# A change to a kernel

A Trainium2 kernel in Tile for eight cores. Each change is traced through the code before it is run; then its result is given, and at the end why.

## The inputs

From the reference program:

~~~python
kernel_name = 'mk_seq_postln_d2_jaxref_r8_6c1e16'
~~~

The reference program's inputs, by name, type and shape, before any split over the cores:

~~~text
L0_attn_x: bfloat16 [4, 512, 512]
L0_attn_A_log: bfloat16 [512, 16]
L0_attn_D: bfloat16 [512]
L0_attn_x_proj_w: bfloat16 [48, 512]
L0_attn_dt_proj_w: bfloat16 [512, 16]
L0_attn_dt_proj_b: bfloat16 [512]
L0_ffn_router_w: bfloat16 [512, 16]
L0_ffn_router_b: bfloat16 [16]
L0_ffn_router_bias: bfloat16 [16]
L0_ffn_ew1: bfloat16 [16, 512, 128]
L0_ffn_eb1: bfloat16 [16, 128]
L0_ffn_ew2: bfloat16 [16, 512, 128]
L0_ffn_eb2: bfloat16 [16, 128]
L0_ffn_ew3: bfloat16 [16, 128, 512]
L0_ffn_eb3: bfloat16 [16, 512]
L0_ffn_sw1: bfloat16 [512, 256]
L0_ffn_sb1: bfloat16 [256]
L0_ffn_sw2: bfloat16 [512, 256]
L0_ffn_sb2: bfloat16 [256]
L0_ffn_sw3: bfloat16 [256, 512]
L0_ffn_sb3: bfloat16 [512]
L1_attn_w_q: bfloat16 [512, 512]
L1_attn_w_k: bfloat16 [512, 512]
L1_attn_w_v: bfloat16 [512, 512]
L1_attn_w_o: bfloat16 [512, 512]
L1_ffn_w1: bfloat16 [1792, 512]
L1_ffn_w1_scale: bfloat16 [14, 4]
L1_ffn_w3: bfloat16 [1792, 512]
L1_ffn_w3_scale: bfloat16 [14, 4]
L1_ffn_w2: bfloat16 [512, 1792]
L1_ffn_w2_scale: bfloat16 [4, 14]
~~~

## The kernel

This version passes the check below. Parts that the changes do not touch are left out, as marked.

~~~python
import ml_dtypes
import numpy as np
import concourse.bass as bass
from concourse import mybir
from concourse.libnrt import PhysicalAddress, get_dma_mask_from_physical, logical_to_physical_core_id
F = mybir.dt.float32
B = mybir.dt.bfloat16
H = mybir.dt.float16
AL = mybir.AluOpType
AF = mybir.ActivationFunctionType
AX = mybir.AxisListType
PSUM = bass.MemoryType.PSUM
ET = mybir.EngineType
AB = ("core_a", "core_b")
ALLC = ("core_a", "core_b", "hbm")
GROUPS = [list(range(8))]
def input_shard_spec():
    return {
        "L0_attn_x": (AB, None, None),
        "L0_attn_A_log": ("hbm", None),
        "L0_attn_D": ("hbm",),
        "L0_attn_dt_proj_w": ("hbm", None),
        "L0_attn_dt_proj_b": ("hbm",),
        "L1_attn_w_q": (ALLC, None),
        "L1_attn_w_k": (ALLC, None),
        "L1_attn_w_v": (AB, "hbm"),
        "L1_attn_w_o": (AB, "hbm"),
        "L1_ffn_w1": ("hbm", AB),
        "L1_ffn_w1_scale": ("hbm", AB),
        "L1_ffn_w3": ("hbm", AB),
        "L1_ffn_w3_scale": ("hbm", AB),
        "L1_ffn_w2": (AB, "hbm"),
        "L1_ffn_w2_scale": (AB, "hbm"),
    }
def _peer(arm, f):
    r = arm.logical % 8
    ph = logical_to_physical_core_id(arm.logical - r + f(r), arm.node_id_4)
    pa = PhysicalAddress.from_phys(ph, node_id=arm.node_id_4)
    return r, pa, get_dma_mask_from_physical(int(arm) % 128, ph)
def kernel(tc, ins, outs):
    nc = tc.nc
# ... lines 42 to 52 left out
    with ExitStack() as ctx:
        P = ctx.enter_context(tc.tile_pool(name="persist", bufs=1))
        def sb(shape, dt=B, name=None, pool=P, **kw):
            return pool.tile(shape, dt, name=name, **kw)
# ... lines 57 to 59 left out
        idHt = sb([128, 128], H, "idH")
        nc.gpsimd.tensor_copy(idHt[:], ident)
        idH = idHt[:]
        tie = cst[:, 128:144]
        selH = cst[:, 145:273]
        ones_col = cst[:, 273:274]
        iot = cst[0:1, 274:290]
        indc = sb([128, 1], F, "indc")
        nc.vector.tensor_copy(indc[:], cst[:, 144:145])
        pid_v = nc.vector.partition_id()
        hb_v = pid_v % 2
        S1cm = tc.tile_pool(name="s1", bufs=1)
# ... lines 72 to 118 left out
        for q in range(4):
            s = slice(q * 4, q * 4 + 4)
            nc.sync.dma_start(out=ew1[:, s], in_=ins["L0_ffn_ew1"][s].rearrange("e (p k) i -> p e k i", k=4))
            nc.sync.dma_start(out=ew2[:, s], in_=ins["L0_ffn_ew2"][s].rearrange("e (p k) i -> p e k i", k=4))
        for a in range(2):
            cs = slice(a * 128, a * 128 + 128)
            nc.sync.dma_start(out=ew1[:, 16 + a], in_=ins["L0_ffn_sw1"][:, cs].rearrange("(p k) i -> p k i", k=4))
            nc.sync.dma_start(out=ew2[:, 16 + a], in_=ins["L0_ffn_sw2"][:, cs].rearrange("(p k) i -> p k i", k=4))
        ones_row = sb([1, 128], B, "ones_row")
        nc.vector.memset(ones_row[:], 1.0)
        nhalf = sb([128, 2], F, "nhalf")
        nc.gpsimd.memset(nhalf[:], -0.5)
        payA = sb([128, 1024], B, "payA")
        payF = sb([128, 2688], B, "payF")
        agA = sb([128, 8, 1024], B, "agA")
        agF = sb([128, 8, 2688], B, "agF")
        rbuf = sb([128, 2, 256], H, "rbuf")
        x2r = sb([128, 2, 4, 128], H, "x2r")
        gat = [sb([128, 8, 512], B, "gat%d" % i) for i in range(2)]
        for g in gat:
            nc.vector.memset(g[:].rearrange("p r d -> p (r d)").bitcast(F), 0.0)
        cc = ctx.enter_context(
            tc.collective(replica_groups=GROUPS, shared_outs=[agA[:], agF[:], rbuf[:], x2r[:], gat[0][:], gat[1][:]], sems=7)
        )
        vb = sb([128, 4, 256], H, "vb")
        x1n = sb([128, 2, 512], H, "x1n")
        def ln_stats(pieces, name, eps=1e-5):
            st = sb([128, 2, 2, 6], F, name + "_st")
            mv = sb([128, 2, 2], F, name + "_mv")
            rs = sb([128, 2], F, name + "_rs")
            for i in range(len(pieces[0])):
                for tb, pcs in enumerate(pieces):
                    nc.vector.bn_stats(out=st[:, tb, i, :], in_=pcs[i])
            for tb, pcs in enumerate(pieces):
                nc.vector.bn_aggr(out=mv[:, tb, :], in_=st[:, tb, 0 : len(pcs), :].rearrange("p a b -> p (a b)"))
            nc.vector.tensor_scalar(out=rs[:], in0=mv[:, :, 1], scalar1=eps, scalar2=None, op0=AL.add)
            nc.gpsimd.tensor_tensor(out=rs[:], in0=rs[:], in1=nhalf[:], op=AL.pow)
            return mv, rs
        def layernorm(vs, dst, name):
            for tb, v in enumerate(vs):
                st = sb([128, 6], F, "%s_st%d" % (name, tb))
                mv = sb([128, 2], F, "%s_mv%d" % (name, tb))
                rs = sb([128, 1], F, "%s_rs%d" % (name, tb))
                nc.vector.bn_stats(out=st[:], in_=v)
                nc.vector.bn_aggr(out=mv[:], in_=st[:])
                nc.vector.tensor_scalar(out=rs[:], in0=mv[:, 1:2], scalar1=1e-5, scalar2=None, op0=AL.add)
                nc.gpsimd.tensor_tensor(out=rs[:], in0=rs[:], in1=nhalf[:, 0:1], op=AL.pow)
                nc.vector.tensor_scalar(out=dst[:, tb, :], in0=v, scalar1=mv[:, 0:1], scalar2=rs[:], op0=AL.subtract, op1=AL.mult)
        with tc.tile_pool(name="ps1", bufs=1, space=PSUM) as PP:
            def tp_tile():
                return PP.tile([128, 1024], B, name="tp", tag="tp", bufs=2)
            xT = sb([128, 4, 512], B, "xT", S1)
            for t in range(4):
                tp = tp_tile()
                for k in range(4):
                    nc.tensor.transpose(tp[:, k * 128 : (k + 1) * 128], xt[:, t, k * 128 : (k + 1) * 128], ident)
                (nc.vector.tensor_copy if t % 2 == 0 else nc.scalar.copy)(
                    out=xT[:, :, t * 128 : (t + 1) * 128], in_=tp[:, 0:512].rearrange("p (k t) -> p k t", k=4)
                )
# ... lines 178 to 187 left out
            xps = PP.tile([128, 2, 512], F, name="xps", tag="bc", bufs=2)
            for t in range(4):
                for k in range(4):
                    nc.tensor.matmul(
                        xps[0:48, 0, t * 128 : (t + 1) * 128], wxT[:, k, :], xT[:, k, t * 128 : (t + 1) * 128],
                        start=(t == 0 and k == 0), stop=(t == 3 and k == 3), skip_group_check=True,
                    )
            xhi = sb([48, 512], H, "xhi", S1)
# ... lines 196 to 198 left out
            dtps = PP.tile([128, 2, 512], F, name="dtps", tag="bc", bufs=2)
# ... lines 200 to 219 left out
            acc = PP.tile([128, 4, 256], F, name="acc", tag="acc")
# ... lines 221 to 232 left out
            def outer(n):
                hc = S1.tile([128, 2, 512], H, name="hc", tag="hc", bufs=3)
                (nc.gpsimd if n in POOLHC else nc.vector).tensor_tensor(
                    out=hc[:], in0=hs[n][:], in1=cs[n][:, 1:2, :].to_broadcast([128, 2, 512]), op=AL.mult
                )
                for t in range(4):
                    for b in range(2):
                        nc.tensor.matmul(
                            acc[:, t, b * 128 : (b + 1) * 128], hc[:, b, t * 128 : (t + 1) * 128], idH,
                            start=False, stop=(n == 15 and t % 2 == 1 and b == 1), skip_group_check=True,
                        )
            sch = ctx.enter_context(ExitStack())
            sch.enter_context(tc.manual_schedule(engines={ET.DVE, ET.Pool}))
            for n in range(16):
# ... lines 247 to 249 left out
                bc = PP.tile([128, 2, 512], F, name="bc", tag="bc", bufs=2)
# ... lines 251 to 253 left out
                bcs = S1.tile([128, 2, 512], H, name="bcs", tag="bcs", bufs=5)
# ... lines 255 to 259 left out
                dBx = S1.tile([128, 2, 512], H, name="dBx", tag="dBx", bufs=4)
                (nc.gpsimd if n else nc.vector).tensor_tensor(out=dBx[:], in0=u[:], in1=bcs[:, 0:1, :].to_broadcast([128, 2, 512]), op=AL.mult)
                h = S1.tile([128, 2, 512], H, name="h", tag="h", bufs=4)
# ... lines 263 to 287 left out
                if n == 5:
                    inc = cc.remote_dma_broadcast_einops(agA[:], payA[:], remote_sem=cc.sems[0], repeat="R p f -> S p R f")
                    cc.wait_inc(cc.sems[0], inc, acquire=[agA[:]])
            outer(15)
            for hf in range(2):
                (nc.scalar.copy if hf else nc.vector.tensor_copy)(out=vb[:, hf * 2 : hf * 2 + 2, :], in_=acc[:, hf * 2 : hf * 2 + 2, :])
            for arm in tc.SwitchCoreId([ET.Pool]):
                r, pa, mask = _peer(arm, lambda r: r ^ 1)
                o = 2 - 2 * (r % 2)
                cc.remote_dma(rbuf[:], vb[:, o : o + 2, :], remote_sem=cc.sems[1], pid=pa.pnc, routing_id=pa.rid, dma_engine_mask=mask)
            cc.wait_inc(cc.sems[1], bin(mask).count("1"), acquire=[rbuf[:]])
            own = [vb[:, bass.ds(hb_v * 2 + tb, 1), :].rearrange("p a c -> p (a c)") for tb in range(2)]
            mv, rs = ln_stats([[own[tb], rbuf[:, tb, :]] for tb in range(2)], "ln1", 1e-5 / 4096)
# ... lines 301 to 314 left out
        def transpose_x(PPool, xn, dst, strided, tag="tpx"):
            for tb in range(2):
                tp = PPool.tile([128, 4, 128], H, name="tpx", tag=tag, bufs=2)
                for k in range(4):
                    src = xn[:, tb, :].rearrange("t (p k) -> t p k", k=4)[:, :, k] if strided else xn[:, tb, k * 128 : (k + 1) * 128]
                    nc.tensor.transpose(tp[:, k, :], src, idH)
                (nc.vector.tensor_copy if tb else nc.scalar.copy)(out=dst[:, :, tb * 128 : (tb + 1) * 128], in_=tp[:])
        Q0 = ctx.enter_context(tc.tile_pool(name="q0", bufs=1))
        x2n = sb([128, 2, 512], H, "x2n", Q0)
        x2T = sb([128, 2, 4, 128], H, "x2T", Q0)
        x3n = sb([128, 2, 512], H, "x3n", Q0)
        qkp = sb([128, 8, 1024], B, "qkp", Q0)
        with tc.tile_pool(name="m", bufs=1) as M, tc.tile_pool(name="psm", bufs=1, space=PSUM) as PP:
# ... lines 328 to 333 left out
            lg = PP.tile([128, 2, 16], F, name="lg", tag="gb", bufs=2)
# ... lines 335 to 338 left out
            mx = sb([128, 2], F, "mx", M)
# ... lines 340 to 369 left out
            for tb in range(2):
# ... lines 371 to 375 left out
                tp = PP.tile([128, 4, 128], H, name="tpx", tag="tpx", bufs=2)
                nc.tensor.transpose(tp[0:16, 0, :], gate[:, tb, :], idH)
                nc.vector.tensor_copy(out=gT[0:16, tb * 128 : (tb + 1) * 128], in_=tp[0:16, 0, :])
            yps = [PP.tile([128, 512], F, name="y%d" % tb, tag="y%d" % tb) for tb in range(2)]
# ... lines 380 to 392 left out
            inc = cc.remote_dma_broadcast_einops(agF[:], payF[:], remote_sem=cc.sems[2], repeat="R p f -> S p R f")
            cc.wait_inc(cc.sems[2], inc, acquire=[agF[:]])
            sch2.close()
            cps = PP.tile([128, 2, 256], F, name="gb", tag="gb", bufs=2)
# ... lines 397 to 407 left out
            nc.vector.max(out=vals[:, 8:16], in_=key[:])
            nc.vector.tensor_scalar(out=key[:], in0=vals[:], scalar1=0.5, scalar2=32.0, op0=AL.is_ge, op1=AL.mult)
            nc.vector.tensor_tensor(out=ids[:, 0:16], in0=key[:], in1=vals[:], op=AL.subtract)
            nc.vector.reduce_sum(out=nus[:], in_=used[:], axis=AX.X)
            nc.vector.tensor_copy(out=ids[:, 16:17], in_=nus[:])
            WORK = [ET.PE, ET.Activation, ET.DVE]
            def load_ids(lo, hi, top):
                _, v = nc.values_load_multi_w_load_instructions(ids[0:1, lo:hi], engines=WORK, min_val=0, max_val=top, skip_runtime_bounds_check_because="sorted expert numbers and their count lie in range by construction")
                return v
            def expert(e, last=False):
                static = isinstance(e, int)
                hps = PP.tile([128, 2, 256], F, name="hps", tag="hps", bufs=2)
                for w, W in enumerate((ew1, ew2)):
                    for k in range(4):
                        lhs = W[:, e, k, :] if static else W[:, bass.ds(e, 1), k, :].rearrange("p a i -> p (a i)")
                        nc.tensor.matmul(hps[:, w, :], lhs, x1T[:, k, :], start=(w == 0 and k == 0), stop=(w == 1 and k == 3), skip_group_check=True)
                if static:
                    b1, b2 = bcol[:, 32 + e - 16 : 33 + e - 16], bcol[:, 34 + e - 16 : 35 + e - 16]
                    w3 = ew3[:, e, :]
                else:
                    b1, b2 = bcol[:, bass.ds(e, 1)], bcol[:, bass.ds(e + 16, 1)]
                    w3 = ew3[:, bass.ds(e, 1), :].rearrange("p a o -> p (a o)")
                s = M.tile([128, 256], F, name="s", tag="s", bufs=3)
                nc.scalar.activation(out=s[:], in_=hps[:, 0, :], func=AF.Silu, bias=b1)
                hg = M.tile([128, 256], B if static else F, name="hg", tag="hg%d" % static, bufs=4)
                nc.vector.scalar_tensor_tensor(out=hg[:], in0=hps[:, 1, :], scalar=b2, in1=s[:], op0=AL.add, op1=AL.mult)
                if not static:
                    gbs = PP.tile([128, 2, 256], F, name="gb", tag="gb", bufs=2)
                    nc.tensor.matmul(gbs[:, 0, :], idH[0:16, bass.ds(e, 1)].to_broadcast([16, 128]), gT[0:16, :], start=True, stop=True)
                    hg2 = M.tile([128, 256], B, name="hg2", tag="hg2", bufs=4)
                    nc.vector.tensor_tensor(out=hg2[:], in0=gbs[:, 0, :], in1=hg[:], op=AL.mult)
                    hg = hg2
                for tb in range(2):
                    nc.tensor.matmul(yps[tb][:], hg[:, tb * 128 : (tb + 1) * 128], w3, start=False, stop=last)
            expert(16)
            expert(17)
            (nused,) = load_ids(16, 17, 16)
            for e in load_ids(0, 6, 15):
                expert(e)
            with tc.If(nused > 6):
                for e in load_ids(6, 10, 15):
                    expert(e)
                with tc.If(nused > 10):
                    for e in load_ids(10, 16, 15):
                        expert(e)
            for tb in range(2):
                nc.tensor.matmul(yps[tb][:], gT[:, tb * 128 : (tb + 1) * 128], eb3x[:], start=False, stop=True)
            layernorm([yps[tb][:] for tb in range(2)], x2n, "ln2")
        agVO = agA[:].rearrange("p (m s2) f -> p m s2 f", s2=2)
        with tc.tile_pool(name="a", bufs=1) as A, tc.tile_pool(name="psa", bufs=1, space=PSUM) as PP:
            for tb in range(2):
                tp = PP.tile([128, 4, 128], H, name="tpx", tag="po", bufs=2)
                for k in range(4):
                    nc.tensor.transpose(tp[:, k, :], x2n[:, tb, k * 128 : (k + 1) * 128], idH)
                (nc.vector.tensor_copy if tb else nc.scalar.copy)(out=x2T[:, tb], in_=tp[:])
                for arm in tc.SwitchCoreId([ET.Pool]):
                    r, pa, mask = _peer(arm, lambda r: r ^ 1)
                    cc.remote_dma(
                        x2r[:, tb].rearrange("p k t -> p (k t)"), x2T[:, tb].rearrange("p k t -> p (k t)"), remote_sem=cc.sems[3 + 3 * tb],
                        pid=pa.pnc, routing_id=pa.rid, dma_engine_mask=mask,
                    )
                cc.wait_inc(cc.sems[3 + 3 * tb], bin(mask).count("1"), acquire=[x2r[:, tb]])
            Va = sb([128, 4, 32, 17], H, "Va", A)
            nc.gpsimd.memset(Va[:, :, :, 16:17], 1.0)
            at = sb([128, 2, 512], H, "at", A)
            aT = sb([128, 4, 256], H, "aT", A)
            shf = sb([128, 1], F, "shf", A)
            nc.gpsimd.memset(shf[:], 70.0)
            rcpall = sb([128, 8, 8], F, "rcpall", A)
            warm = sb([128, 1], F, "warm", A)
            Ks, Qp, Qa, pos, pts, sq = {}, {}, {}, {}, {}, {}
            def bank(tag="prj"):
                return PP.tile([128, 512], F, name="prj", tag=tag, bufs=2 if tag == "po" else 1)
            def proj_q(g, ps, act=False):
                for k in range(4):
                    nc.tensor.matmul(ps, qkp[:, g, k * 128 : (k + 1) * 128], x2T[:, :, k, :], start=(k == 0), stop=(k == 3))
                Qp[g] = A.tile([128, 256], H, name="Qp", tag="Qp", bufs=4)
                if act:
                    nc.scalar.mul(out=Qp[g][:], in_=ps, mul=0.25)
                else:
                    nc.vector.tensor_scalar(out=Qp[g][:], in0=ps, scalar1=0.25, scalar2=None, op0=AL.mult)
            def squares(g, act=False):
                sq[g] = A.tile([128, 768], B, name="sq", tag="sq", bufs=3)
                if act:
                    nc.scalar.activation(out=sq[g][:, 256:768], in_=Ks[g][:], func=AF.Square)
                else:
                    nc.gpsimd.tensor_tensor(out=sq[g][:, 256:768], in0=Ks[g][:], in1=Ks[g][:], op=AL.mult)
                nc.gpsimd.tensor_tensor(out=sq[g][:, 0:256], in0=Qp[g][:], in1=Qp[g][:], op=AL.mult)
            def proj_k(g, ps, parts=(0, 1)):
                for s in parts:
                    for k in range(4):
                        nc.tensor.matmul(ps[:, s * 256 : (s + 1) * 256], qkp[:, g, 512 + k * 128 : 640 + k * 128], (x2T, x2r)[s][:, :, k, :], start=(s == 0 and k == 0), stop=(s == 1 and k == 3), skip_group_check=True)
                if 1 not in parts:
                    return
                Ks[g] = A.tile([128, 512], H, name="Ks", tag="Ks", bufs=5)
                nc.vector.tensor_scalar(out=Ks[g][:], in0=ps, scalar1=indc[:], scalar2=None, op0=AL.add)
            bds = {}
            def bound_a(g):
                nk, nq = bank(), bank("mx")
                nc.tensor.matmul(nk[:], selH, sq[g][:, 256:768], start=True, stop=True)
                nc.tensor.matmul(nq[:, 0:256], selH, sq[g][:, 0:256], start=True, stop=True)
                km = A.tile([128, 1], F, name="km", tag="km", bufs=2)
                nc.vector.tensor_reduce(out=km[:], in_=nk[:], axis=AX.X, op=AL.max)
                bds[g] = A.tile([128, 256], F, name="bd", tag="bd", bufs=2)
                nc.vector.tensor_scalar(out=bds[g][:], in0=nq[:, 0:256], scalar1=km[:], scalar2=1.02, op0=AL.mult, op1=AL.mult)
            def bound_b(g):
                rt = A.tile([128, 256], mybir.dt.int32, name="rt", tag="rt", bufs=2)
                nc.vector.tensor_scalar(out=rt[:], in0=bds[g][:].bitcast(mybir.dt.int32), scalar1=0.5, scalar2=532676608.0, op0=AL.mult, op1=AL.add)
                q = A.tile([128, 256], H, name="Qa", tag="Qa", bufs=4)
                nc.vector.tensor_tensor(out=q[:], in0=Qp[g][:], in1=rt[:].bitcast(F), op=AL.subtract)
                Qa[2 * g], Qa[2 * g + 1] = q[:, 0:128], q[:, 128:256]
            def maxpass(g):
                mps = bank()
                for qb in range(2):
                    nm = A.tile([128, 128], H, name="negm", tag="negm", bufs=2)
                    nc.vector.memset(nm[:], 0.0)
                    for j in range(4):
                        sp = bank("mx")
                        pr = slice(32 * j, 32 * j + 32)
                        nc.tensor.matmul(sp[:], Qp[g][pr, qb * 128 : (qb + 1) * 128], Ks[g][pr, :], start=True, stop=True)
                        nc.vector.tensor_reduce(out=nm[:, 32 * j + 16 : 32 * j + 17], in_=sp[:], axis=AX.X, op=AL.max, negate=True)
                    nc.tensor.matmul(mps[:, qb * 128 : (qb + 1) * 128], nm[:], idH, start=(qb == 0), stop=(qb == 1), skip_group_check=True)
                q = A.tile([128, 256], H, name="Qa", tag="Qa", bufs=4)
                nc.vector.tensor_tensor(out=q[:], in0=mps[:, 0:256], in1=Qp[g][:], op=AL.add)
                Qa[2 * g], Qa[2 * g + 1] = q[:, 0:128], q[:, 128:256]
            def soft(u, s, bias=0.0):
                g = u // 2
                sT = PP.tile([128, 2, 4, 128], F, name="sT", tag="sT", bufs=2)
                for kb in range(4):
                    for jj in range(2):
                        j = 2 * s + jj
                        pr = slice(32 * j, 32 * j + 32)
                        nc.tensor.matmul(sT[:, jj, kb, :], Ks[g][pr, kb * 128 : (kb + 1) * 128], Qa[u][pr, :], start=(kb == 0), stop=(kb == 3), skip_group_check=True)
                pts[u, s] = A.tile([128, 2, 4, 128], B, name="pt", tag="pt", bufs=3)
                nc.scalar.activation(out=pts[u, s][:], in_=sT[:], func=AF.Exp, bias=bias)
            def pv(u, s):
                g, qb = u // 2, u % 2
                if qb == 0 and s == 0:
                    pos[g] = PP.tile([128, 2, 4, 32], F, name="po", tag="po", bufs=2)
                for jj in range(2):
                    j = 2 * s + jj
                    for kb in range(4):
                        nc.tensor.matmul(
                            pos[g][:, qb, j, 0:17], pts[u, s][:, jj, kb, :], Va[:, kb, g * 4 + j, :],
                            start=(qb == 0 and j == 0 and kb == 0), stop=(qb == 1 and j == 3 and kb == 3), skip_group_check=True,
                        )
            def norm(g):
                po = pos[g]
                rcp = rcpall[:, g, :].rearrange("p (q j) -> p q j", q=2)
                nc.vector.reciprocal(out=rcp, in_=po[:, :, :, 16])
                nc.vector.tensor_tensor(
                    out=at[:, :, g * 64 : (g + 1) * 64].rearrange("p q (j c) -> p q j c", c=16), in0=po[:, :, :, 0:16],
                    in1=rcp.unsqueeze(3).to_broadcast([128, 2, 4, 16]), op=AL.mult,
                )
            def feat(k):
                tp = PP.tile([128, 2, 128], H, name="tpo", tag="mx", bufs=1)
                for tb in range(2):
                    nc.tensor.transpose(tp[:, tb, :], at[:, tb, k * 128 : (k + 1) * 128], idH)
                nc.vector.tensor_copy(out=aT[:, k, :].rearrange("p (t c) -> p t c", t=2), in_=tp[:])
            def project_out(name):
                vps = []
                for tb in range(2):
                    ps = bank("po")
                    nc.tensor.matmul(ps[:], idH, x2n[:, tb, :], start=True, stop=False)
                    for k in range(4):
                        o = 768 + (k % 2) * 128
                        nc.tensor.matmul(ps[:], aT[:, k, tb * 128 : (tb + 1) * 128], agVO[:, :, k // 2, o : o + 128], start=False, stop=(k == 3))
                    vps.append(ps[:])
                layernorm(vps, x3n, name)
            with tc.manual_schedule(engines={ET.PE, ET.Activation, ET.DVE}):
                nc.scalar.activation(out=warm[:], in_=shf[:], func=AF.Exp, scale=0.0)
                def proj_v(kp):
                    ps = PP.tile([128, 2, 512], F, name="sT", tag="sT", bufs=2)
                    xx = (x2T, x2r)[kp]
                    for k2 in range(2):
                        for d in range(4):
                            o = 512 + (d % 2) * 128
                            nc.tensor.matmul(ps[:, k2, :], xx[:, k2, d, :], agVO[:, :, d // 2, o : o + 128], start=(d == 0), stop=(d == 3))
                    nc.scalar.copy(out=Va[:, 2 * kp : 2 * kp + 2, :, 0:16], in_=ps[:].rearrange("p k (h c) -> p k h c", c=16))
                kps = {0: bank("po"), 1: bank("po")}
                proj_q(0, bank()[:, 0:256], True)
                proj_k(0, kps[0][:], (0,))
                proj_q(1, bank("mx")[:, 0:256], True)
                proj_k(1, kps[1][:], (0,))
                proj_q(2, bank()[:, 0:256], True)
                proj_k(0, kps[0][:], (1,))
                squares(0, True)
                proj_k(1, kps[1][:], (1,))
                proj_v(0)
                bound_a(0)
                bound_b(0)
                squares(1, True)
                proj_k(2, bank("po")[:])
                squares(2, True)
                proj_v(1)
                bound_a(1)
                bound_b(1)
                for u in range(16):
                    g = u // 2
                    more = g + 3 < 8
                    soft(u, 0, shf[:])
                    if u:
                        pv(u - 1, 1)
                    if u and u % 2 == 0:
                        norm(g - 1)
                        if g + 1 < 8:
                            bound_b(g + 1)
                    if more and u % 2 == 0:
                        kps[g] = bank("prj" if u else "po")
                        proj_k(g + 3, kps[g][:], (0,))
                    if more and u % 2 == 1:
                        proj_q(g + 3, bank("mx")[:, 0:256])
                        squares(g + 3)
                    soft(u, 1, shf[:])
                    if more and u % 2 == 0:
                        proj_k(g + 3, kps[g][:], (1,))
                    pv(u, 0)
                    if u in (6, 10, 14):
                        feat((u - 6) // 4)
                    if u % 2 == 1 and g + 2 < 8:
                        bound_a(g + 2)
                pv(15, 1)
                norm(7)
                feat(3)
            okm = sb([128, 64], F, "okm", A)
            okl = sb([128, 1], F, "okl", A)
            okb = sb([128, 1], B, "okb", A)
            oki = sb([1, 1], mybir.dt.int32, "oki", A)
            rall = rcpall[:].rearrange("p a b -> p (a b)")
            nc.vector.tensor_scalar(out=okm[:], in0=rall, scalar1=1e28, scalar2=None, op0=AL.is_le)
            nc.vector.scalar_tensor_tensor(out=okm[:], in0=rall, scalar=1e-33, in1=okm[:], op0=AL.is_ge, op1=AL.mult)
            nc.vector.tensor_reduce(out=okl[:], in_=okm[:], axis=AX.X, op=AL.min)
            nc.vector.tensor_copy(out=okb[:], in_=okl[:])
            okp = bank()
            nc.tensor.matmul(okp[0:1, 0:1], okb[:], ones_col, start=True, stop=True)
            nc.vector.tensor_copy(out=oki[:], in_=okp[0:1, 0:1])
            project_out("ln3")
            safe = nc.values_load(oki[0:1, 0:1], engines=[ET.PE, ET.Activation, ET.DVE, ET.Pool, ET.SP], min_val=0, max_val=128)
            with tc.If(safe < 128):
                for g in range(8):
                    proj_k(g, bank()[:])
                    proj_q(g, bank()[:, 0:256])
                    maxpass(g)
                    for u in (2 * g, 2 * g + 1):
                        for s in range(2):
                            soft(u, s)
                            pv(u, s)
                    norm(g)
                for k in range(4):
                    feat(k)
                project_out("ln3b")
        with tc.tile_pool(name="f", bufs=1) as Fp, tc.tile_pool(name="psf", bufs=1, space=PSUM) as PP:
            x3T = sb([128, 4, 256], H, "x3T", Fp)
            transpose_x(PP, x3n, x3T, False)
            hT = sb([128, 14, 256], B, "hT", Fp)
            yps = [PP.tile([128, 512], F, name="fy%d" % tb, tag="y%d" % tb) for tb in range(2)]
            ag2 = agF[:].rearrange("p (m s2) f -> p m s2 f", s2=2)
            for n in range(14):
                hps = PP.tile([128, 2, 256], F, name="hps", tag="hps", bufs=4)
                for w in range(2):
                    for k in range(4):
                        o = w * 896 + (n % 7) * 128
                        nc.tensor.matmul(hps[:, w, :], agF[:, 2 * k + n // 7, o : o + 128], x3T[:, k, :], start=(w == 0 and k == 0), stop=(w == 1 and k == 3), skip_group_check=True)
                s = Fp.tile([128, 256], F, name="s", tag="s", bufs=3)
                nc.scalar.activation(out=s[:], in_=hps[:, 0, :], func=AF.Silu)
                nc.vector.tensor_tensor(out=hT[:, n, :], in0=hps[:, 1, :], in1=s[:], op=AL.mult)
            o4 = sb([128, 2, 512], B, "o4", Fp)
            for tb in range(2):
                nc.tensor.matmul(yps[tb][:], idH, x3n[:, tb, :], start=True, stop=False)
                for n in range(14):
                    o = 1792 + (n % 7) * 128
                    nc.tensor.matmul(yps[tb][:], hT[:, n, tb * 128 : (tb + 1) * 128], ag2[:, :, n // 7, o : o + 128], start=False, stop=(n == 13))
            layernorm([yps[tb][:] for tb in range(2)], o4, "ln4")
            for tb in range(2):
                for arm in tc.SwitchCoreId([ET.Pool]):
                    base = arm.logical - arm.logical % 8
                    phys = [logical_to_physical_core_id(base + i, arm.node_id_4) for i in range(8)]
                    masks = [get_dma_mask_from_physical(phys[i] % 128, phys[0]) for i in range(8)]
                    r = arm.logical % 8
                    if r:
                        pa = PhysicalAddress.from_phys(phys[0], node_id=arm.node_id_4)
                        cc.remote_dma(gat[tb][:, r, :], o4[:, tb, :], remote_sem=cc.sems[4 + tb], pid=pa.pnc, routing_id=pa.rid, dma_engine_mask=masks[r])
                    else:
                        nc.gpsimd.tensor_copy(gat[tb][:, 0, :], o4[:, tb, :])
                        cc.wait_inc(cc.sems[4 + tb], sum(bin(m).count("1") for m in masks[1:]), acquire=[gat[tb][:, 1:8, :]])
                for q in range(4):
                    (nc.sync, nc.scalar)[q % 2].dma_start(
                        out=out[q].rearrange("(r t p) d -> t p r d", r=2, t=2)[tb],
                        in_=gat[tb][:, 2 * q : 2 * q + 2, :],
                    )
~~~

## The check

Each version is built for the chip and then run in the instruction-level simulator with its race detector on. The run must end, and the outputs must be finite and agree with the reference within bounds. A version can fail by a data race, a semaphore race, a deadlock, NaN or inf, wrong values, a read of memory that it has not written, or a refusal by the build. The simulator fills memory that was never written with NaN and refuses most reads of bytes that still belong to an earlier tile. Tile gives a tile its slot at its first write; tiles of one tag take their slots in the order in which the code first writes them, while other ready work may be reordered; a deadlock over slots is found when the kernel is built.

## Change 1, to the kernel above

~~~diff
--- before.py
+++ after.py
@@ -14,6 +14,9 @@
 AB = ("core_a", "core_b")
 ALLC = ("core_a", "core_b", "hbm")
 GROUPS = [list(range(8))]
+KG = ((0,), (1, 2), (3, 4), (5, 6, 7))
+KSH = ((1, 256), (2, 258), (2, 258), (3, 258))
+KLOC = {g: (m, i) for m, gs in enumerate(KG) for i, g in enumerate(gs)}
 def input_shard_spec():
     return {
         "L0_attn_x": (AB, None, None),
@@ -133,12 +136,13 @@
         agA = sb([128, 8, 1024], B, "agA")
         agF = sb([128, 8, 2688], B, "agF")
         rbuf = sb([128, 2, 256], H, "rbuf")
-        x2r = sb([128, 2, 4, 128], H, "x2r")
+        KR = [sb([128, n, w], H, "KR%d" % m) for m, (n, w) in enumerate(KSH)]
+        VR = sb([128, 2, 32, 17], H, "VR")
         gat = [sb([128, 8, 512], B, "gat%d" % i) for i in range(2)]
         for g in gat:
             nc.vector.memset(g[:].rearrange("p r d -> p (r d)").bitcast(F), 0.0)
         cc = ctx.enter_context(
-            tc.collective(replica_groups=GROUPS, shared_outs=[agA[:], agF[:], rbuf[:], x2r[:], gat[0][:], gat[1][:]], sems=7)
+            tc.collective(replica_groups=GROUPS, shared_outs=[agA[:], agF[:], rbuf[:], VR[:], gat[0][:], gat[1][:]] + [t[:] for t in KR], sems=10)
         )
         vb = sb([128, 4, 256], H, "vb")
         x1n = sb([128, 2, 512], H, "x1n")
@@ -460,15 +464,11 @@
                 for k in range(4):
                     nc.tensor.transpose(tp[:, k, :], x2n[:, tb, k * 128 : (k + 1) * 128], idH)
                 (nc.vector.tensor_copy if tb else nc.scalar.copy)(out=x2T[:, tb], in_=tp[:])
-                for arm in tc.SwitchCoreId([ET.Pool]):
-                    r, pa, mask = _peer(arm, lambda r: r ^ 1)
-                    cc.remote_dma(
-                        x2r[:, tb].rearrange("p k t -> p (k t)"), x2T[:, tb].rearrange("p k t -> p (k t)"), remote_sem=cc.sems[3 + 3 * tb],
-                        pid=pa.pnc, routing_id=pa.rid, dma_engine_mask=mask,
-                    )
-                cc.wait_inc(cc.sems[3 + 3 * tb], bin(mask).count("1"), acquire=[x2r[:, tb]])
-            Va = sb([128, 4, 32, 17], H, "Va", A)
-            nc.gpsimd.memset(Va[:, :, :, 16:17], 1.0)
+            KO = [sb([128, n, w], H, "KO%d" % m, A) for m, (n, w) in enumerate(KSH)]
+            VO = sb([128, 2, 32, 17], H, "VO", A)
+            for t in KO[1:]:
+                nc.gpsimd.memset(t[:, :, 257:258], 0.0)
+            nc.gpsimd.memset(VO[:, :, :, 16:17], 1.0)
             at = sb([128, 2, 512], H, "at", A)
             aT = sb([128, 4, 256], H, "aT", A)
             shf = sb([128, 1], F, "shf", A)
@@ -478,6 +478,16 @@
             Ks, Qp, Qa, pos, pts, sq = {}, {}, {}, {}, {}, {}
             def bank(tag="prj"):
                 return PP.tile([128, 512], F, name="prj", tag=tag, bufs=2 if tag == "po" else 1)
+            def pair_send(dst, src, sem):
+                for arm in tc.SwitchCoreId([ET.Pool]):
+                    r, pa, mask = _peer(arm, lambda r: r ^ 1)
+                    cc.remote_dma(dst, src, remote_sem=cc.sems[sem], pid=pa.pnc, routing_id=pa.rid, dma_engine_mask=mask)
+                cc.wait_inc(cc.sems[sem], bin(mask).count("1"), acquire=[dst])
+            def send_k(m):
+                pair_send(KR[m][:].rearrange("p a c -> p (a c)"), KO[m][:].rearrange("p a c -> p (a c)"), (3, 6, 7, 8)[m])
+            def keys(g, kb, pr=slice(0, 128)):
+                m, i = KLOC[g]
+                return (KO, KR)[kb // 2][m][pr, i, (kb % 2) * 128 : (kb % 2) * 128 + 128]
             def proj_q(g, ps, act=False):
                 for k in range(4):
                     nc.tensor.matmul(ps, qkp[:, g, k * 128 : (k + 1) * 128], x2T[:, :, k, :], start=(k == 0), stop=(k == 3))
@@ -486,33 +496,51 @@
                     nc.scalar.mul(out=Qp[g][:], in_=ps, mul=0.25)
                 else:
                     nc.vector.tensor_scalar(out=Qp[g][:], in0=ps, scalar1=0.25, scalar2=None, op0=AL.mult)
-            def squares(g, act=False):
-                sq[g] = A.tile([128, 768], B, name="sq", tag="sq", bufs=3)
+            def square_q(g, act=False):
+                sq[g] = A.tile([128, 256], B, name="sqq", tag="sqq", bufs=3)
                 if act:
-                    nc.scalar.activation(out=sq[g][:, 256:768], in_=Ks[g][:], func=AF.Square)
+                    nc.scalar.activation(out=sq[g][:], in_=Qp[g][:], func=AF.Square)
                 else:
-                    nc.gpsimd.tensor_tensor(out=sq[g][:, 256:768], in0=Ks[g][:], in1=Ks[g][:], op=AL.mult)
-                nc.gpsimd.tensor_tensor(out=sq[g][:, 0:256], in0=Qp[g][:], in1=Qp[g][:], op=AL.mult)
-            def proj_k(g, ps, parts=(0, 1)):
-                for s in parts:
+                    nc.gpsimd.tensor_tensor(out=sq[g][:], in0=Qp[g][:], in1=Qp[g][:], op=AL.mult)
+            def proj_k(gs, ps):
+                for i, g in enumerate(gs):
                     for k in range(4):
-                        nc.tensor.matmul(ps[:, s * 256 : (s + 1) * 256], qkp[:, g, 512 + k * 128 : 640 + k * 128], (x2T, x2r)[s][:, :, k, :], start=(s == 0 and k == 0), stop=(s == 1 and k == 3), skip_group_check=True)
-                if 1 not in parts:
-                    return
-                Ks[g] = A.tile([128, 512], H, name="Ks", tag="Ks", bufs=5)
-                nc.vector.tensor_scalar(out=Ks[g][:], in0=ps, scalar1=indc[:], scalar2=None, op0=AL.add)
-            bds = {}
-            def bound_a(g):
-                nk, nq = bank(), bank("mx")
-                nc.tensor.matmul(nk[:], selH, sq[g][:, 256:768], start=True, stop=True)
-                nc.tensor.matmul(nq[:, 0:256], selH, sq[g][:, 0:256], start=True, stop=True)
+                        nc.tensor.matmul(
+                            ps[:, i * 256 : (i + 1) * 256], qkp[:, g, 512 + k * 128 : 640 + k * 128], x2T[:, :, k, :],
+                            start=(i == 0 and k == 0), stop=(i == len(gs) - 1 and k == 3), skip_group_check=True,
+                        )
+            def own(gs):
+                m, i = KLOC[gs[0]]
+                return KO[m][:, i : i + len(gs), 0:256]
+            def evac_k(gs, ps):
+                nc.vector.tensor_scalar(out=own(gs), in0=ps[:, 0 : 256 * len(gs)].rearrange("p (i c) -> p i c", c=256), scalar1=indc[:], scalar2=None, op0=AL.add)
+            def square_k(src, n, act=False):
+                t = A.tile([128, 512], B, name="sqk", tag="sqk", bufs=3)
+                o = t[:, 0 : 256 * n].rearrange("p (i c) -> p i c", c=256)
+                if act:
+                    nc.scalar.activation(out=o, in_=src, func=AF.Square)
+                else:
+                    nc.gpsimd.tensor_tensor(out=o, in0=src, in1=src, op=AL.mult)
+                return t[:, 0 : 256 * n]
+            def norms_k(sqt, dst, ps):
+                n = sqt.shape[1]
+                nc.tensor.matmul(ps[:, 0:n], selH, sqt, start=True, stop=True)
+                nc.vector.tensor_reduce(out=dst, in_=ps[:, 0:n].rearrange("p (i c) -> p i c", c=256), axis=AX.X, op=AL.max)
+            def kmax(gs, T=None):
+                m, i = KLOC[gs[0]]
+                return (T or KO)[m][:].bitcast(B)[:, i : i + len(gs), 256]
+            km0 = sb([128, 2], F, "km0", A)
+            def bound(g, nq=None):
+                if nq is None:
+                    nq = bank("mx")[:, 0:256]
+                    nc.tensor.matmul(nq, selH, sq[g][:], start=True, stop=True)
                 km = A.tile([128, 1], F, name="km", tag="km", bufs=2)
-                nc.vector.tensor_reduce(out=km[:], in_=nk[:], axis=AX.X, op=AL.max)
-                bds[g] = A.tile([128, 256], F, name="bd", tag="bd", bufs=2)
-                nc.vector.tensor_scalar(out=bds[g][:], in0=nq[:, 0:256], scalar1=km[:], scalar2=1.02, op0=AL.mult, op1=AL.mult)
-            def bound_b(g):
+                pair = (kmax((g,)), kmax((g,), KR)) if g else (km0[:, 0:1], km0[:, 1:2])
+                nc.vector.tensor_tensor(out=km[:], in0=pair[0], in1=pair[1], op=AL.max)
+                bd = A.tile([128, 256], F, name="bd", tag="bd", bufs=2)
+                nc.vector.tensor_scalar(out=bd[:], in0=nq, scalar1=km[:], scalar2=1.02, op0=AL.mult, op1=AL.mult)
                 rt = A.tile([128, 256], mybir.dt.int32, name="rt", tag="rt", bufs=2)
-                nc.vector.tensor_scalar(out=rt[:], in0=bds[g][:].bitcast(mybir.dt.int32), scalar1=0.5, scalar2=532676608.0, op0=AL.mult, op1=AL.add)
+                nc.vector.tensor_scalar(out=rt[:], in0=bd[:].bitcast(mybir.dt.int32), scalar1=0.5, scalar2=532676608.0, op0=AL.mult, op1=AL.add)
                 q = A.tile([128, 256], H, name="Qa", tag="Qa", bufs=4)
                 nc.vector.tensor_tensor(out=q[:], in0=Qp[g][:], in1=rt[:].bitcast(F), op=AL.subtract)
                 Qa[2 * g], Qa[2 * g + 1] = q[:, 0:128], q[:, 128:256]
@@ -524,7 +552,8 @@
                     for j in range(4):
                         sp = bank("mx")
                         pr = slice(32 * j, 32 * j + 32)
-                        nc.tensor.matmul(sp[:], Qp[g][pr, qb * 128 : (qb + 1) * 128], Ks[g][pr, :], start=True, stop=True)
+                        for kb in range(4):
+                            nc.tensor.matmul(sp[:, kb * 128 : (kb + 1) * 128], Qp[g][pr, qb * 128 : (qb + 1) * 128], keys(g, kb, pr), start=(kb == 0), stop=(kb == 3), skip_group_check=True)
                         nc.vector.tensor_reduce(out=nm[:, 32 * j + 16 : 32 * j + 17], in_=sp[:], axis=AX.X, op=AL.max, negate=True)
                     nc.tensor.matmul(mps[:, qb * 128 : (qb + 1) * 128], nm[:], idH, start=(qb == 0), stop=(qb == 1), skip_group_check=True)
                 q = A.tile([128, 256], H, name="Qa", tag="Qa", bufs=4)
@@ -537,7 +566,7 @@
                     for jj in range(2):
                         j = 2 * s + jj
                         pr = slice(32 * j, 32 * j + 32)
-                        nc.tensor.matmul(sT[:, jj, kb, :], Ks[g][pr, kb * 128 : (kb + 1) * 128], Qa[u][pr, :], start=(kb == 0), stop=(kb == 3), skip_group_check=True)
+                        nc.tensor.matmul(sT[:, jj, kb, :], keys(g, kb, pr), Qa[u][pr, :], start=(kb == 0), stop=(kb == 3), skip_group_check=True)
                 pts[u, s] = A.tile([128, 2, 4, 128], B, name="pt", tag="pt", bufs=3)
                 nc.scalar.activation(out=pts[u, s][:], in_=sT[:], func=AF.Exp, bias=bias)
             def pv(u, s):
@@ -548,7 +577,7 @@
                     j = 2 * s + jj
                     for kb in range(4):
                         nc.tensor.matmul(
-                            pos[g][:, qb, j, 0:17], pts[u, s][:, jj, kb, :], Va[:, kb, g * 4 + j, :],
+                            pos[g][:, qb, j, 0:17], pts[u, s][:, jj, kb, :], (VO, VR)[kb // 2][:, kb % 2, g * 4 + j, :],
                             start=(qb == 0 and j == 0 and kb == 0), stop=(qb == 1 and j == 3 and kb == 3), skip_group_check=True,
                         )
             def norm(g):
@@ -574,60 +603,69 @@
                         nc.tensor.matmul(ps[:], aT[:, k, tb * 128 : (tb + 1) * 128], agVO[:, :, k // 2, o : o + 128], start=False, stop=(k == 3))
                     vps.append(ps[:])
                 layernorm(vps, x3n, name)
-            with tc.manual_schedule(engines={ET.PE, ET.Activation, ET.DVE}):
+            with tc.manual_schedule(engines={ET.PE, ET.Activation, ET.DVE, ET.Pool}):
                 nc.scalar.activation(out=warm[:], in_=shf[:], func=AF.Exp, scale=0.0)
-                def proj_v(kp):
-                    ps = PP.tile([128, 2, 512], F, name="sT", tag="sT", bufs=2)
-                    xx = (x2T, x2r)[kp]
-                    for k2 in range(2):
-                        for d in range(4):
-                            o = 512 + (d % 2) * 128
-                            nc.tensor.matmul(ps[:, k2, :], xx[:, k2, d, :], agVO[:, :, d // 2, o : o + 128], start=(d == 0), stop=(d == 3))
-                    nc.scalar.copy(out=Va[:, 2 * kp : 2 * kp + 2, :, 0:16], in_=ps[:].rearrange("p k (h c) -> p k h c", c=16))
-                kps = {0: bank("po"), 1: bank("po")}
+                ps = bank("po")
+                proj_k((0,), ps)
+                evac_k((0,), ps)
+                send_k(0)
                 proj_q(0, bank()[:, 0:256], True)
-                proj_k(0, kps[0][:], (0,))
-                proj_q(1, bank("mx")[:, 0:256], True)
-                proj_k(1, kps[1][:], (0,))
-                proj_q(2, bank()[:, 0:256], True)
-                proj_k(0, kps[0][:], (1,))
-                squares(0, True)
-                proj_k(1, kps[1][:], (1,))
-                proj_v(0)
-                bound_a(0)
-                bound_b(0)
-                squares(1, True)
-                proj_k(2, bank("po")[:])
-                squares(2, True)
-                proj_v(1)
-                bound_a(1)
-                bound_b(1)
-                for u in range(16):
-                    g = u // 2
-                    more = g + 3 < 8
-                    soft(u, 0, shf[:])
-                    if u:
-                        pv(u - 1, 1)
-                    if u and u % 2 == 0:
+                ps = bank("po")
+                proj_k((1, 2), ps)
+                evac_k((1, 2), ps)
+                so = square_k(own((0,)), 1, True)
+                square_q(0, True)
+                s12 = square_k(own((1, 2)), 2, True)
+                ps = PP.tile([128, 2, 512], F, name="sT", tag="sT", bufs=2)
+                for k2 in range(2):
+                    for d in range(4):
+                        o = 512 + (d % 2) * 128
+                        nc.tensor.matmul(ps[:, k2, :], x2T[:, k2, d, :], agVO[:, :, d // 2, o : o + 128], start=(d == 0), stop=(d == 3))
+                nc.scalar.copy(out=VO[:, :, :, 0:16], in_=ps[:].rearrange("p k (h c) -> p k h c", c=16))
+                pair_send(VR[:].rearrange("p a h c -> p (a h c)"), VO[:].rearrange("p a h c -> p (a h c)"), 9)
+                nq0 = bank("mx")
+                norms_k(so, km0[:, 0:1], nq0)
+                nc.tensor.matmul(nq0[:, 256:512], selH, sq[0][:], start=True, stop=True)
+                norms_k(s12, kmax((1, 2)), bank("po"))
+                send_k(1)
+                proj_q(1, bank()[:, 0:256])
+                square_q(1)
+                sr = square_k(KR[0][:], 1, True)
+                norms_k(sr, km0[:, 1:2], bank("po"))
+                bound(0, nq0[:, 256:512])
+                for k in range(34):
+                    g, r = k // 4, k % 4
+                    if k < 32:
+                        soft(k // 2, k % 2, shf[:])
+                    if k > 1:
+                        pv((k - 2) // 2, k % 2)
+                    if r == 0 and g + 2 < 8:
+                        proj_q(g + 2, bank()[:, 0:256])
+                        square_q(g + 2)
+                    if r == 1 and g:
                         norm(g - 1)
-                        if g + 1 < 8:
-                            bound_b(g + 1)
-                    if more and u % 2 == 0:
-                        kps[g] = bank("prj" if u else "po")
-                        proj_k(g + 3, kps[g][:], (0,))
-                    if more and u % 2 == 1:
-                        proj_q(g + 3, bank("mx")[:, 0:256])
-                        squares(g + 3)
-                    soft(u, 1, shf[:])
-                    if more and u % 2 == 0:
-                        proj_k(g + 3, kps[g][:], (1,))
-                    pv(u, 0)
-                    if u in (6, 10, 14):
-                        feat((u - 6) // 4)
-                    if u % 2 == 1 and g + 2 < 8:
-                        bound_a(g + 2)
-                pv(15, 1)
-                norm(7)
+                    if r == 1 and g + 1 < 8:
+                        bound(g + 1)
+                    if k in (2, 6):
+                        gs, ps = ((3, 4), (5, 6))[k // 6], bank()
+                        proj_k(gs, ps)
+                        evac_k(gs, ps)
+                        sk = square_k(own(gs), 2)
+                    if k == 10:
+                        ps = bank()
+                        proj_k((7,), ps)
+                        evac_k((7,), ps)
+                        s7 = square_k(own((7,)), 1)
+                    if k == 5:
+                        norms_k(sk, kmax((3, 4)), bank("mx"))
+                        send_k(2)
+                    if k == 9:
+                        norms_k(sk, kmax((5, 6)), bank("mx"))
+                    if k == 13:
+                        norms_k(s7, kmax((7,)), bank("mx"))
+                        send_k(3)
+                    if k in (11, 19, 27):
+                        feat(k // 8 - 1)
                 feat(3)
             okm = sb([128, 64], F, "okm", A)
             okl = sb([128, 1], F, "okl", A)
@@ -645,7 +683,6 @@
             safe = nc.values_load(oki[0:1, 0:1], engines=[ET.PE, ET.Activation, ET.DVE, ET.Pool, ET.SP], min_val=0, max_val=128)
             with tc.If(safe < 128):
                 for g in range(8):
-                    proj_k(g, bank()[:])
                     proj_q(g, bank()[:, 0:256])
                     maxpass(g)
                     for u in (2 * g, 2 * g + 1):
~~~

### Trace

1. Hunks in order.
   - `KG`, `KSH`, `KLOC` put eight key groups into four messages of 1, 2, 2, 3 groups, widths 256, 258, 258, 258.
   - `x2r` goes. `KR[0..3]` and `VR` join `shared_outs`; `sems` goes from 7 to 10.
   - The x2T exchange on semaphores 3 and 6 goes. `KO`, `VO` replace `Va`, with memsets of column 257 and of the ones column.
   - New `pair_send`, `send_k`, `keys`, `square_q`, `square_k`, `evac_k`, `norms_k`, `kmax`, `km0`, `bound`. Tags `sq` and `Ks` go; `sqq` and `sqk` (3 buffers each) come.
   - `maxpass`, `soft`, `pv` read `keys(...)` and `(VO, VR)[kb // 2]`.
   - Pool joins the manual schedule. The loop has 34 steps, with `pv` two steps behind `soft`.
   - The fallback loses its `proj_k`.

2. Do key and value orders agree? `proj_k` streams `x2T[:, :, k, :]`, 2×128 tokens, so columns 0:128 are token block 0. `keys(g, kb)` takes block `kb % 2` of KO for kb 0, 1 and of KR for 2, 3. `VO[:, k2]` comes from `x2T[:, k2, d, :]`, and `pv` takes index `kb % 2` of VO or VR by `kb // 2`. Each probability block meets its own values.

3. Is all of KO written before it is sent? KO[0] has 256 columns, all from `evac_k((0,), ps)`. For KO[1], `evac_k((1, 2), ps)` fills 0:256, `norms_k(s12, kmax((1, 2)), ...)` fills column 256 of both rows, and the memset fills 257; `send_k(1)` comes next. KO[2] gets maxima at k=5, then `send_k(2)`. KO[3] gets rows 0 and 1 at k=9, row 2 at k=13, then `send_k(3)`. VO has columns 0:16 from the ACT copy and 16 from the memset. No unwritten byte travels.

4. Is the bitcast maximum legal? `kmax((1,2))` is `KO[1][:].bitcast(B)[:, 0:2, 256]`, shape [128,2]; the reduction input is [128,2,256], so shapes match. Column 256 starts at byte 512, the next row's at 1028: both multiples of 2. The result is a maximum, not a sum, and `maxpass` already reduces into a 16-bit tile. The readback pairs two [128,1] bf16 SBUF operands, both starting at partition 0, into fp32 `km`. Group 0 uses fp32 `km0`; `kmax` is never called for it.

5. Does bf16 rounding break the bound? The rounding loses at most about 0.4%; `scalar2=1.02` exceeds that. The constant 532676608 is 127·2^22, for which the halved bit pattern overestimates the root. The subtracted value is also common to one query's keys and cancels in softmax.

6. Semaphores: 0, 1, 2 are earlier; `(3, 6, 7, 8)[m]` for keys; 9 for values; 4 and 5 for the final gather. Ten indices, each with one exchange. A shared counter is excluded by the indexing.

7. PSUM banks: sT 2×2, po 2, prj 1, mx 1, a sum of 8. `nq0` holds group 0's key norms in columns 0:256, then query norms in 256:512. The second `start=True` clears bits, not data, as the Trainium skill's PSUM page says. The DVE read of the first half and the PE write of the second touch one bank; Tile serializes that pair. The bank is freed by `bound(0, nq0[:, 256:512])` before `bound(1)` takes mx at k=1.

8. Can the buffers lock? In the manual schedule po runs K0, K12, norms of s12, norms of sr, then `pos[0]` at k=2; each of these four has its DVE reader ahead of that. `pos[1]` comes at k=6, after `norm(0)` at k=5. prj is taken at k=0, 2, 4, 6, 8, 10, 12, ..., each evacuated in the same step. mx at k=5 serves `bound(2)` and then `norms_k(sk, ...)`; the first is read by DVE before the second's reduction in DVE order. `feat` takes mx at 11, 19, 27. No cycle appears.

9. Loop trips.
   - k=0: `soft(0,0)` uses Qa[0] from `bound(0)`.
   - k=2: `pv(0,0)` opens `pos[0]`; K3 and K4 are projected.
   - k=5: `pv(1,1)` precedes `norm(0)`; `bound(2)` needs KR[1], sent earlier.
   - k=9: `bound(3)` needs KR[2], sent at k=5.
   - k=17: `bound(5)` needs KR[3], sent at k=13.
   - k=33: `pv(15,1)`, then `norm(7)`; `feat(3)` follows.

   `feat(0)` at 11 follows `norm(1)` at 9. pt has three buffers: steps k, k-1, k-2 are live, and step k's exp takes the slot that `pv` released at k-1.

10. Can the two cores wait on each other? If `wait_inc` stalls Pool, Pool's order is K0, V, K1, `square_q(1)`, ... on both cores. Each sends before it waits. V's source needs ACT's copy, which stands before `sr`; K1's needs `norms_k(s12)`, which stands before the norms of `sr` on PE and DVE. `send_k(2)` needs DVE to pass `bound(2)`, hence KR[1], already sent by then. `send_k(3)` at k=13 needs `bound(4)`, hence KR[2], sent at k=5. No cycle.

11. Are remote landings ordered with readers? The former x2r wait is replaced by `cc.wait_inc(cc.sems[sem], ..., acquire=[dst])` for every KR and VR, covering the whole tile. KR and VR sit in the one-buffer persist pool with no other local writer. KO and VO are not rewritten after sending.

12. Small tiles: `sqk` is so, s12, sr, s34, s56, s7; `sk` is consumed at k=5 before it is rebound at k=6. Qp with four buffers holds g+1 and g+2 once `proj_q(g + 2)` has run. The name `own` is rebound after the printed uses of the list; lines 301 to 314 are left out but stand earlier.

13. Fallback: `keys` reads KO and KR, complete by then, and `maxpass` fills four 128-column blocks of one bank from one row tile with one start. No removed name is read in the printed lines.

14. Space: persist loses 2048 bytes and gains 4124+2176, about 4.2 KiB. Pool A loses 14080 (Va, Ks, sq) and gains about 10.9 KiB, close to 3 KiB less. The total cannot be formed, because persist and S1 lines are left out. Message rows of 516, 1032, 1548 and 2176 bytes are whole elements; the Trainium skill states no multiple for a remote row.

15. Weighing: no printed line gives a fault. The riskiest new access is `bound` reading the maximum that arrived inside KR; the `acquire=[dst]` wait and the `norms_k` before each `send_k` close it. The remaining doubts are the unseen space total and an ordering rule of the builder for sends inside a Pool manual schedule, although the earlier broadcast at `n == 5` is of that kind. A pass is forecast.

Verdict before the run: it passes the check (chance of passing: 75 in 100).

### Result

The version passed the check.

## Why change 1 passed

A near version produced NaN or inf:

~~~text
concourse.bass_interp.WorkerFailure: Worker process crashed during simulation: 2 (exit code 1), 8 (exit code 1)
Worker 2 raised bass_rust.NonfiniteError: KO2_1752 has 2 nan elements, 0.0030281007751937986%
(The other workers' errors are in this exception's `raised`, and on stderr.)
~~~

From that version to this one:

~~~diff
--- before.py
+++ after.py
@@ -467,4 +467,6 @@
             KO = [sb([128, n, w], H, "KO%d" % m, A) for m, (n, w) in enumerate(KSH)]
             VO = sb([128, 2, 32, 17], H, "VO", A)
+            for t in KO[1:]:
+                nc.gpsimd.memset(t[:, :, 257:258], 0.0)
             nc.gpsimd.memset(VO[:, :, :, 16:17], 1.0)
             at = sb([128, 2, 512], H, "at", A)
@@ -527,5 +529,5 @@
             def kmax(gs, T=None):
                 m, i = KLOC[gs[0]]
-                return (T or KO)[m][:].bitcast(F)[:, i : i + len(gs), 128]
+                return (T or KO)[m][:].bitcast(B)[:, i : i + len(gs), 256]
             km0 = sb([128, 2], F, "km0", A)
             def bound(g, nq=None):
~~~

The place most likely to break is the norm maximum packed into the fp16 key tile, because `KO` travels as an fp16 operand of `cc.remote_dma`. In the near version `kmax` used `bitcast(F)` at column 128. That is bytes 512 to 515 of a row, so fp16 columns 256 and 257. The low half of the fp32 maximum, mantissa bits, then sits in column 256 and is read as fp16. Where its bits 14 to 10 are all ones, it reads as NaN or inf.

The message fits: `KO2_1752 has 2 nan elements`, and 2 of 128·2·258 = 66048 is the printed percentage. The high half could look non-finite only for a maximum of at least 2^121. Workers 2 and 8 are the ones listed as crashed. The reading instruction is not named; likely it is the `send_k(2)` copy.

`.bitcast(B)[:, i : i + len(gs), 256]` stores only a bf16 value, which is an fp32's upper half, so the fp16 view stays finite. Column 257 then has no other writer, and the copy still sends it; `nc.gpsimd.memset(t[:, :, 257:258], 0.0)` fills it. Leaving out that memset alone is not run. That the sent tile is tested for finiteness as fp16 is read from the message's percentage, which counts fp16 elements; the message states no rule.

On a chip. No chip run of this version is shown, and a pass in the simulator leaves that open.

The trace in hindsight. Step 3 was half of it: the memset fills column 257. Steps 4 and 5 checked the bitcast's shape, alignment and rounding, but not how bf16 bits read as fp16 in the sent tile, the point that decides the case.

Step 14 is false twice. "Message rows of 516" should be 512, since `KO[0]` is one row of 256 fp16. "gains about 10.9 KiB" should be about 10.7 KiB: 4124 + 2176 + 1536 + 3072 + 8 = 10916 bytes. Step 15's "the `norms_k` before each `send_k`" is too wide: no `norms_k` stands before `send_k(0)`, whose tile carries no maximum.

The run settles the doubts of steps 14 and 15 on space and on sends inside the Pool manual schedule, for build and simulator. The space total rested on left-out lines. Step 10's conditional Pool stall does not arise: `wait_inc` holds no engine by default.

To carry over. When a value of one dtype is stored by bitcast in a tile that is later copied under another dtype, check that every element that the copy reads is both written and finite as the copy's dtype. An fp32 in two fp16 elements can fail by its low half, while a bf16 fails only for huge magnitudes.
